# A change to a kernel

A Trainium2 kernel in raw Bass. Each change is traced through the code before it is run; then its result is given, and at the end why.

## The inputs

The reference program's inputs, by name, type and shape:

~~~text
x: float32 [50000, 64]
src: int32 [50000]
dst: int32 [50000]
edge_attr_64: float32 [50000, 64]
edge_type_2: int32 [50000]
L0_gnn_weight: float32 [64, 64]
L0_gnn_bias: float32 [64]
L1_gnn_W: float32 [128, 64]
L1_gnn_b: float32 [64]
L2_gnn_W_l: float32 [64, 256]
L2_gnn_b_l: float32 [256]
L2_gnn_W_r: float32 [64, 256]
L2_gnn_b_r: float32 [256]
L2_gnn_W_e: float32 [64, 256]
L2_gnn_att: float32 [4, 64]
L2_gnn_bias: float32 [64]
L2_gnn_gamma: float32 [64]
L2_gnn_beta: float32 [64]
L3_gnn_W0: float32 [2, 64, 64]
L3_gnn_Ws0: float32 [64, 64]
L3_gnn_b0: float32 [64]
L3_gnn_W1: float32 [2, 64, 64]
L3_gnn_Ws1: float32 [64, 64]
L3_gnn_b1: float32 [64]
L3_gnn_W2: float32 [2, 64, 64]
L3_gnn_Ws2: float32 [64, 64]
L3_gnn_b2: float32 [64]
~~~

## The kernel

This version passes the check below. Parts that the changes do not touch are left out, as marked.

~~~python
import concourse.bass as bass
from concourse import mybir
from contextlib import ExitStack
P = 128
F = 64
HEADS = 4
HF = HEADS * F
HS = 7
BODY = 2 * HS
NBLK = 4
NEG = -1.0e30
SKIP = 2 ** 20
WT = HS + 1
WR = WT * P
SPLIT = 5
BAND = 2
FRONT = P
# ... lines 18 to 22 left out
def build_gnn(nc, a, out):
# ... lines 24 to 28 left out
    NP = T * P
    R = T // NBLK
    GI = T // BODY
    NS = T // HS
# ... lines 33 to 37 left out
    dst_all = scratch("dst_rows", (ER,))
    dst_rows = dst_all[FRONT:ER]
    node_h = scratch("node_h", (NP, F))
    node_g = scratch("node_g", (NP, F))
# ... lines 42 to 46 left out
    type_all = scratch("type_rows", (ER,))
# ... lines 48 to 50 left out
    dst_win = scratch("dst_win", (NS * WR,))
    type_win = scratch("type_win", (NS * WR,))
# ... lines 53 to 58 left out
    gat_rows = scratch("gat_rows", (F, NP))
# ... lines 60 to 63 left out
    tiles = lambda ap: ap.rearrange("(t p) f -> p t f", p=P)
    ctx = ExitStack()
    with ctx:
        sb = lambda name, shape, dt=f32: ctx.enter_context(nc.sbuf_tensor(name, shape, dt))
        sem = lambda name: ctx.enter_context(nc.semaphore(name))
        bank = [ctx.enter_context(nc.psum_tensor(f"bank{i}", [P, 512], f32)) for i in range(8)]
        ident = sb("ident", [P, P])
        x_sb = sb("x_sb", [P, T, F])
# ... lines 72 to 75 left out
        dst_f, is_last, prev_f, norm, rs_send, upd_scale, inv_cnt = (per_tile[:, k, :] for k in range(1, 8))
# ... lines 77 to 79 left out
        eps = sb("eps", [P, 1])
# ... lines 81 to 213 left out
                    def body(i, first):
                        for s in range(2):
                            A.mul(low[:, s, :], dig[:, 1, bass.ds(i * BODY + s * HS, HS)], -1.0)
                            act.drain()
                            for t in range(SPLIT):
                                A.activation(dist[:, t, :], iota_b[:, :], ACT.Abs, bias=low[:, s, t:t + 1], scale=1.0)
                            act.drain()
                            if not first:
                                act.wait_ge(counted, 2 * i + s - 1)
                            A.activation(lo[:, s, 0, 0:SPLIT, :], dist[:, :, :], ACT.Relu, bias=onesP[:, 0:1], scale=-1.0).then_inc(oh_low, 1)
# ... lines 224 to 288 left out
                    def body(i, first):
                        for s in range(2):
                            if not first:
                                dve.wait_ge(counted, 2 * i + s - 1)
                            for t in range(HS):
                                for j in range(2):
                                    g = i * BODY + s * HS + t
                                    ins = v.tensor_scalar(hi[:, s, j, t, :], iota_b[:, 0:HI], dig[:, 2 * j, bass.ds(g, 1)], None, ALU.is_equal)
                                    if j == 1 or t >= SPLIT:
                                        ins = v.tensor_scalar(lo[:, s, j, t, :], iota_b[:, :], dig[:, 2 * j + 1, bass.ds(g, 1)], None, ALU.is_equal)
                            ins.then_inc(oh, 1)
# ... lines 300 to 346 left out
                    def body(i, first):
                        for s in range(2):
                            pe.wait_ge(oh, 2 * i + s + 1)
                            pe.wait_ge(oh_low, 2 * i + s + 1)
                            for t in range(HS):
                                for j in range(2):
                                    for k in range(2):
                                        ins = nc.tensor.matmul(bank[4 + j][0:R, k * 256:(k + 1) * 256], hi[:, s, j, t, k * R:(k + 1) * R],
                                                               lo[:, s, j, t, :], start=False, stop=False)
                            ins.then_inc(counted, 1)
# ... lines 357 to 452 left out
                    def body(i, first, last):
                        if uses_gather:
                            gather(i, 1, first)
                        scatter(i, 0)
                        if uses_gather and not last:
                            gather(i + 1, 0, False)
                        scatter(i, 1)
# ... lines 460 to 528 left out
                    def body(i, first, last):
                        for s in range(2):
                            pe.wait_ge(built[s], i + 1)
                            if direct:
                                pe.wait_ge(gathered[s], PER * (i + 1))
                            if kind == "wide":
                                pe.wait_ge(side_in[s], side_total(i, s, last))
                            if not direct:
                                pe.wait_ge(msg_ok[s], i + 1)
                            tile_sums(i, s, 0, first)
                            for t in range(HS):
                                if t + 1 < HS:
                                    tile_sums(i, s, t + 1, first)
                                tile_carry(i, s, t, first)
# ... lines 543 to 549 left out
                    def body(i, first):
                        for s in range(2):
                            if kind == "gat":
                                act.wait_ge(exp_in[s], i + 1)
                                nc.scalar.activation(ex[:, s, :, :], ex[:, s, :, :], ACT.Exp).then_inc(exp_ok[s], 1)
                            if not first:
                                act.wait_ge(scat[s], PER * i)
                            for t in range(HS):
                                act.wait_ge(sums_ok, i * BODY + s * HS + t + 1)
                                nc.scalar.copy(tot[:, s, t, :], bank[t][:, 0:W]).then_inc(tot_ok, 1)
# ... lines 560 to 610 left out
                    def body(i, first):
                        for s in range(2):
                            at = bass.ds((i * BODY + s * HS) * P, HS * P)
                            tl = bass.ds(i * BODY + s * HS, HS)
                            pool.wait_ge(h_ok[s], i + 1)
                            if scaled is not None:
                                pool.wait_ge(g_ok[s], i + 1)
                            pool.sem_inc(go, 1)
                            if kind == "conv":
                                pool.dma_start(tiles(node_h[at, :]), h[:, s, :, :]).then_inc(stored[s], 16)
                            if scaled is not None:
                                pool.dma_start(tiles(node_g[at, :]), g[:, s, :, :]).then_inc(stored[s], 16)
                            else:
                                pool.dma_start(tiles(node_g[at, :]), h[:, s, :, :]).then_inc(stored[s], 16)
# ... lines 625 to 799 left out
        def edge_scores(tag):
            with nc.cleanup_on_exit(), ExitStack() as c, nc.Block() as block:
                tb = lambda name, shape, dt=f32: c.enter_context(nc.sbuf_tensor(tag + name, shape, dt))
                sm = lambda name: nc.alloc_semaphore(tag + name)
# ... lines 804 to 819 left out
                    def body(i, first):
                        for s in range(2):
                            attributes(i, s, first)
                            sp.wait_ge(gathered[s], PER * (i + 1))
                            sp.dma_start(tiles(edge_h[bass.ds((i * BODY + s * HS) * P, HS * P), :]), cat[:, s, :, 0:F]).then_inc(kept[s], 16)
# ... lines 825 to 937 left out
        def edge_rows(tag):
            with nc.cleanup_on_exit(), ExitStack() as c, nc.Block() as block:
                tb = lambda name, shape, dt=f32: c.enter_context(nc.sbuf_tensor(tag + name, shape, dt))
                sm = lambda name: nc.alloc_semaphore(tag + name)
# ... lines 942 to 997 left out
                def _(pe):
# ... lines 999 to 1016 left out
                    def own_rows(n):
# ... lines 1018 to 1020 left out
                        for k, (t0, t1) in enumerate(PAIRS):
# ... lines 1022 to 1024 left out
                            for t in range(t0, t1):
                                to = z_bank(g)[:, (t - t0) * HF:(t - t0 + 1) * HF]
# ... lines 1027 to 1029 left out
                    def edge_tiles(n):
# ... lines 1031 to 1033 left out
                        for k, (t0, t1) in enumerate(PAIRS):
                            g = block_no(n, EDGE, k)
                            pe.wait_ge(lz_ok, g - 3)
                            for t in range(t0, t1):
                                to = z_bank(g)[:, (t - t0) * HF:(t - t0 + 1) * HF]
# ... lines 1039 to 1085 left out
                def _(dve):
# ... lines 1087 to 1097 left out
                    def scores(n, kind):
                        leaky(n, kind)
                        to = (amax, alpha)[kind][:, n * HS:(n + 1) * HS, :]
# ... lines 1101 to 1108 left out
        def segment_max(tag, windows):
            with nc.cleanup_on_exit(), ExitStack() as c, nc.Block() as block:
                tb = lambda name, shape, dt=f32: c.enter_context(nc.sbuf_tensor(tag + name, shape, dt))
                sm = lambda name: nc.alloc_semaphore(tag + name)
# ... lines 1113 to 1122 left out
                nxt_in, x_ok, lasts_ok, exp_ok, x_out = (sm(n) for n in ("nxt_in", "x_ok", "lasts_ok", "exp_ok", "x_out"))
                key_in, turned, ends_ok, ends_out, e_in, em_ok, em_out, back_in, m_ok, backT = (
# ... lines 1125 to 1176 left out
                def _(dve):
# ... lines 1178 to 1199 left out
                    L = 2 * T
# ... lines 1201 to 1237 left out
        def attend(tag):
            with nc.cleanup_on_exit(), ExitStack() as c, nc.Block() as block:
                tb = lambda name, shape, dt=f32: c.enter_context(nc.sbuf_tensor(tag + name, shape, dt))
                sm = lambda name: nc.alloc_semaphore(tag + name)
                two = lambda name: [sm(f"{name}{s}") for s in range(2)]
# ... lines 1243 to 1248 left out
                loaded, scaled, turned, copied, z_ok, y_ok, z_used, d_ok, e_ok, agg_ok, aT, aT_copied, prod, o_ok, stored, stat, used, first_z, stat_end, go = (
# ... lines 1250 to 1257 left out
                    def body(i, first):
                        for s in range(2):
                            at = bass.ds((i * BODY + s * HS) * P, HS * P)
                            if not first:
                                sp.wait_ge(used, 2 * i + s - 1)
                            sp.dma_start(cat[:, s, :, 0:F], tiles(node_g[at, :])).then_inc(loads[s], 16)
                            sp.dma_start(cat[:, s, :, F:2 * F], tiles(sums_w[at, F:2 * F])).then_inc(loads[s], 16)
                            sp.dma_start(sums[:, s, :, :], tiles(sums_a[at, :])).then_inc(loads[s], 16)
# ... lines 1266 to 1404 left out
        def variance(tag):
            with nc.cleanup_on_exit(), ExitStack() as c, nc.Block() as block:
                tb = lambda name, shape, dt=f32: c.enter_context(nc.sbuf_tensor(tag + name, shape, dt))
                sm = lambda name: nc.alloc_semaphore(tag + name)
                o = tb("o", [P, 2, HS, F]); dev = tb("dev", [P, 2, HS, F]); sq = tb("sq", [P, 2, HS, F]); var = tb("var", [P, 2, F])
                o_in = [sm(f"o_in{s}") for s in range(2)]
                dev_ok, sq_ok, summed, done, v_ok, sd_ok = (sm(n) for n in ("dev_ok", "sq_ok", "summed", "done", "v_ok", "sd_ok"))
                @block.sync
                def _(sp):
                    def body(i, first):
                        for s in range(2):
                            if not first:
                                sp.wait_ge(dev_ok, 2 * i + s - 1)
                            sp.dma_start(o[:, s, :, :], tiles(gat_out[bass.ds((i * BODY + s * HS) * P, HS * P), :])).then_inc(o_in[s], 16)
# ... lines 1419 to 1424 left out
                    def body(i, first):
                        for s in range(2):
                            dve.wait_ge(o_in[s], 16 * (i + 1))
                            if not first:
                                dve.wait_ge(sq_ok, 2 * i + s - 1)
                            v.tensor_tensor(dev[:, s, :, :], o[:, s, :, :], mu[:, :].unsqueeze(1).to_broadcast((P, HS, F)), ALU.subtract)
                            v.drain()
                            v.tensor_tensor(dev[:, s, :, :], dev[:, s, :, :], real[:, bass.ds(i * BODY + s * HS, HS)].unsqueeze(2).to_broadcast((P, HS, F)), ALU.mult).then_inc(dev_ok, 1)
# ... lines 1433 to 1443 left out
                    def body(i, first):
                        for s in range(2):
                            act.wait_ge(dev_ok, 2 * i + s + 1)
                            if not first:
                                act.wait_ge(summed, 2 * i + s - 1)
                            nc.scalar.activation(sq[:, s, :, :], dev[:, s, :, :], ACT.Square).then_inc(sq_ok, 1)
# ... lines 1450 to 1462 left out
        def plan():
            with nc.cleanup_on_exit(), ExitStack() as c, nc.Block() as block:
                tb = lambda name, shape, dt=f32: c.enter_context(nc.sbuf_tensor("pl_" + name, shape, dt))
                sm = lambda name: nc.alloc_semaphore("pl_" + name)
# ... lines 1467 to 1474 left out
                def _(sp):
                    blk = lambda lo: dst_rows[lo:lo + NP].rearrange("(b r p) -> r b p", r=R, p=P)
                    for to, lo in ((key, 0), (nxt, 1)):
                        sp.dma_start(to[:, :].rearrange("r (b p) -> r b p", p=P), blk(lo)).then_inc(keys_in, 16)
                    sp.wait_ge(inv_sb, 1)
                    for k, to in enumerate((inv_row, upd_row)):
                        sp.dma_start(to.rearrange("(b r p) -> r b p", r=R, p=P), invr[:, k, :].rearrange("r (b p) -> r b p", p=P)).then_inc(inv_out, 16)
# ... lines 1482 to 1496 left out
                def _(dve):
# ... lines 1498 to 1513 left out
                    begin = slots(first[:, :])[:, :, 0]
# ... lines 1515 to 1549 left out
        def window_numbers():
            with nc.cleanup_on_exit(), ExitStack() as c, nc.Block() as block:
                tb = lambda name, shape, dt=f32: c.enter_context(nc.sbuf_tensor("wn_" + name, shape, dt))
                sm = lambda name: nc.alloc_semaphore("wn_" + name)
# ... lines 1554 to 1559 left out
                def _(sp):
                    for j, of in enumerate((dst_win, type_win)):
                        sp.dma_start(winr[:, j, :, :], of.rearrange("(g n p) -> n g p", g=NG, p=P)).then_inc(wins_in, 16)
# ... lines 1563 to 1573 left out
                def _(dve):
# ... lines 1575 to 1585 left out
                    for q in range(BAND):
                        v.tensor_tensor(ids[:, :, :, q], winT[:, :, q:q + HS], at, ALU.subtract)
        def clear_sums():
            with nc.cleanup_on_exit(), ExitStack() as c, nc.Block() as block:
                zero = c.enter_context(nc.sbuf_tensor("cl_zero", [P, 28 * F], f32))
                ready, zeroed = nc.alloc_semaphore("cl_ready"), nc.alloc_semaphore("cl_zeroed")
# ... lines 1592 to 1604 left out
        def normalise(dve, j, s, tl, xn, bs, ln, var_ok, sd_ok, ln_ok, conv, meanwhile=None):
            v = nc.vector
            L = lambda r: ln[:, s, r, :]
            for t in range(HS):
                v.bn_stats(bs[:, s, t, :], xn[:, s, t, :])
            v.drain()
            v.tensor_tensor(L(0), bs[:, s, :, 1], bs[:, s, :, 4], ALU.add)
            v.tensor_tensor(L(1), bs[:, s, :, 1], bs[:, s, :, 4], ALU.subtract)
            v.tensor_tensor(L(2), bs[:, s, :, 2], bs[:, s, :, 5], ALU.add)
            v.drain()
            v.tensor_tensor(L(1), L(1), L(1), ALU.mult)
            v.drain()
            v.scalar_tensor_tensor(L(3), L(1), F / 4.0, L(2), ALU.mult, ALU.add).then_inc(var_ok[s], 1)
            if meanwhile is not None:
                meanwhile()
            dve.wait_ge(sd_ok[s], j + 1)
            v.reciprocal(L(5), L(4))
            v.drain()
            ins = v.scalar_tensor_tensor(L(6), L(0), -0.5, L(5), ALU.mult, ALU.mult)
            if conv:
                v.drain()
# ... lines 1626 to 1720 stand in the diff
                sm = lambda name: nc.alloc_semaphore(tag + name)
                two = lambda name: [sm(f"{name}{s}") for s in range(2)]
                typed, conv, sage = kind == "typed", kind == "conv", kind == "sage"
                final = typed and k == 2
                norms = not typed
                M = F if sage else 2 * F
                win = tb("win", [P, 2, WT, F]) if typed else None
                msg = tb("msg", [P, 2, WT, M])
                S = tb("S", [P, 2, BAND * HS, P])
                own = None if conv else tb("own", [P, 2, HS + 1, 2 * F if sage else F])
                Wpad = tb("Wpad", [2 * F, 2, F]) if typed else None
                inv_r = None if typed else tb("inv_r", [P, 2, HS * P])
                aT = tb("aT", [P, 2, HS * P])
                loopT = aT
                hT = tb("hT", [P, 2, (HS + 1) // 2 * P]) if typed else None
                o = tb("o", [P, 2, HS, F])
                xn = lent(alpha, 2 * HS * F, lambda shape: tb("xn", shape)); h = lent(amax, 2 * HS * F, lambda shape: tb("h", shape))
                g = tb("g", [P, 2, HS, F]) if conv else None
                bs = tb("bs", [P, 2, HS, 6]); ln = tb("ln", [P, 2, 8, HS])
                win_in, S_ok, msg_ok = two("win_in"), two("S_ok"), two("msg_ok")
                agg_ok, aT_ok, loop_ok, loop_out, prod, o_free = two("agg_ok"), two("aT_ok"), two("loop_ok"), two("loop_out"), two("prod"), two("o_free")
                x_ok, x_kept, var_ok, sd_ok, ln_ok, h_ok, stored, go = two("x_ok"), two("x_kept"), two("var_ok"), two("sd_ok"), two("ln_ok"), two("h_ok"), two("stored"), sm("go")
                n_win = {"conv": 1, "sage": 2, "typed": 1}[kind]
                inv_in = two("inv_in")
                scaled = two("scaled")
# ... lines 1746 to 1749 left out
                rows_in = two("rows_in")
# ... lines 1751 to 1765 left out
                def _(sp):
# ... lines 1767 to 1769 left out
                    def windows(n):
                        j, s = n // 2, n % 2
                        begin = nc.sync.value_load(starts[0:1, n:n + 1], min_val=0, max_val=FRONT + NP)
# ... lines 1773 to 1777 left out
                        if conv:
                            sp.dma_start(msg[:, s, :, F:2 * F], tiles(attr_all[bass.ds(begin, WR), :])).then_inc(win_in[s], 16)
# ... lines 1780 to 1788 left out
                        to = win[:, s, :, :] if typed else msg[:, s, :, 0:F]
                        sp.dma_start(to, tiles(edge_all[bass.ds(begin, WR), :])).then_inc(rows_in[s], 16)
                    def factors(n):
# ... lines 1792 to 1794 left out
                        of, rows = (inv_row, slice(F, 2 * F)) if conv else (upd_row, slice(0, F))
                        sp.dma_start(inv_r[rows, s, :], of[n * HS * P:(n + 1) * HS * P].rearrange("(o n) -> o n", o=1).to_broadcast((F, HS * P))).then_inc(inv_in[s], 16)
# ... lines 1797 to 1810 left out
                def _(pe):
                    def sums(j, s, first):
# ... lines 1813 to 1823 left out
                        pe.sem_inc(go, 1)
                        for b, (t0, t1) in enumerate(CH):
                            for t in range(t0, t1):
                                col = slice((t - t0) * P, (t - t0 + 1) * P)
                                to = bank[2 * s + b][0:M, col]
# ... lines 1829 to 1838 left out
                    def products(j, s, first):
# ... lines 1840 to 1844 left out
                        pe.sem_inc(go, 1)
# ... lines 1846 to 1860 left out
                    def body(j, first, last):
                        sums(j, 1, first)
                        products(j, 0, first)
                        if not last:
                            sums(j + 1, 0, False)
                        products(j, 1, first)
# ... lines 1867 to 1871 left out
                def _(act):
# ... lines 1873 to 1883 left out
                    def rows_out(j, s, first):
# ... lines 1885 to 1916 left out
                        elif isinstance(j, int) and j == GI - 1 and j * BODY + s * HS + HS > FULL:
                            to = FULL - (j * BODY + s * HS)
# ... lines 1919 to 1925 left out
                    def body(j, first, last):
                        evacuate(j, 1, first)
                        rows_out(j, 0, first)
                        if not last:
                            evacuate(j + 1, 0, False)
                        rows_out(j, 1, first)
# ... lines 1932 to 1935 left out
                    for s in range(2):
                        n = FULL - ((GI - 1) * BODY + s * HS)
                        last = 1 if n >= HS else (1 if n > 0 else 0) + (1 if REM else 0)
# ... lines 1939 to 1942 left out
                def _(dve):
# ... lines 1944 to 1976 left out
                    def update(j, s, first):
                        tl = bass.ds(j * BODY + s * HS, HS)
# ... lines 1979 to 2010 left out
                        def body(j, first, last):
                            for s in range(2):
                                if not last:
                                    matrices(j + 1, s, False)
                                update(j, s, first)
# ... lines 2016 to 2043 left out
        def attention_weights():
            with nc.cleanup_on_exit(), ExitStack() as c, nc.Block() as block:
# ... lines 2046 to 2048 left out
                zeroed, loaded = nc.alloc_semaphore("aw_zeroed"), nc.alloc_semaphore("aw_loaded")
# ... lines 2050 to 2088 left out
        def attention(tag):
            with nc.cleanup_on_exit(), ExitStack() as c, nc.Block() as block:
                tb = lambda name, shape, dt=f32: c.enter_context(nc.sbuf_tensor(tag + name, shape, dt))
                sm = lambda name: nc.alloc_semaphore(tag + name)
                two = lambda name: [sm(f"{name}{s}") for s in range(2)]
                E8 = 2 * HEADS
                MW = HF + E8
                ACT_TILES = 4
# ... lines 2097 to 2105 left out
                M = carve(early, [P, 2, WT, MW]); own = carve(early, [P, 2, HS, F])
# ... lines 2107 to 2124 left out
                def _(sp):
                    def load(n):
                        s = n % 2
                        begin = nc.sync.value_load(starts[0:1, n:n + 1], min_val=0, max_val=FRONT + NP)
                        at = slice(n * HS * P, (n + 1) * HS * P)
                        if n >= 2:
                            sp.wait_ge(M_ok, n - 1)
                        sp.dma_start(win[:, s, :, :], tiles(edge_all[bass.ds(begin, WR), :])).then_inc(win_in[s], 16)
                        if n >= 2:
                            sp.wait_ge(sums_ok, NB * (n - 1))
                        sp.dma_start(M[:, s, :, HF:MW], tiles(exp_all[bass.ds(begin, WR), :])).then_inc(ex_in[s], 16)
                        if n >= 2:
                            sp.wait_ge(scaled, NB * (n - 1))
                        sp.dma_start(own[:, s, :, :], tiles(node_g[at, :])).then_inc(own_in[s], 16)
                    def store(n):
                        sp.wait_ge(o_ok, 2 * n + 2)
                        sp.dma_start(gat_rows[:, n * HS * P:(n + 1) * HS * P], oT[:, :]).then_inc(stored, 16)
# ... lines 2142 to 2207 left out
                def _(act):
                    A = nc.scalar
                    def exps(n):
                        act.wait_ge(d_ok, n + 1)
# ... lines 2212 to 2220 left out
                    def turned(n):
                        for k, (b, q, to) in enumerate(TURNS):
# ... lines 2223 to 2226 left out
                            A.copy(aggT[:, q, t0 * P:t1 * P], bank[to][:, 0:(t1 - t0) * P]).then_inc(aT_read, 1)
                    def outputs(n):
                        if n >= 1:
                            act.wait_ge(stored, 16 * n)
                            act.wait_ge(stat_ok, n)
                        for b, (t0, t1) in enumerate(CH):
                            act.wait_ge(out_made, 2 * n + b + 1)
                            A.activation(oT[:, t0 * P:t1 * P], bank[5 + b][0:F, 0:(t1 - t0) * P], ACT.Identity, bias=o_col[:, 0:1], scale=1.0 / HEADS).then_inc(o_ok, 1)
# ... lines 2235 to 2245 left out
                    act.wait_ge(var_ok, 1)
                    A.activation(mv[:, 2:3], mv[:, 1:2], ACT.Sqrt, bias=eps[0:F, 0:1]).then_inc(sd_ok, 1)
                @block.vector
                def _(dve):
                    v = nc.vector
                    def matrices(n):
# ... lines 2252 to 2254 left out
                        v.tensor_tensor(S[:, s, :, :], node_id[:, :].unsqueeze(1).to_broadcast((P, BAND * HS, P)),
                                        edge_id[:, n * BAND * HS:(n + 1) * BAND * HS].unsqueeze(2).to_broadcast((P, BAND * HS, P)), ALU.is_equal).then_inc(S_ok, 1)
                    def messages(n):
# ... lines 2258 to 2260 left out
                        v.tensor_tensor(M[:, s, :, 0:HF].rearrange("p t (h f) -> p t h f", h=HEADS), win[:, s, :, :].unsqueeze(2).to_broadcast((P, WT, HEADS, F)),
                                        M[:, s, :, HF:HF + HEADS].unsqueeze(3).to_broadcast((P, WT, HEADS, F)), ALU.mult).then_inc(M_ok, 1)
                    def differences(n):
                        tl = slice(n * HS, (n + 1) * HS)
# ... lines 2265 to 2272 left out
                        v.tensor_tensor(d[:, 1, :, :], amax[:, tl, :], mm[:, :, :], ALU.subtract).then_inc(d_ok, 1)
                    def weights(n):
# ... lines 2275 to 2281 left out
                        v.tensor_tensor(cc[:, :, :, :], d[:, :, :, :], den[:, 0:1, :, :].to_broadcast((P, 2, HS, HEADS)), ALU.mult).then_inc(c_ok, 1)
                    def moments(n):
# ... lines 2284 to 2291 left out
                        v.sem_inc(stat_ok, 1)
                    def scale(n):
                        s = n % 2
                        dve.wait_ge(own_in[s], 16 * (n // 2 + 1))
                        k = HS - ACT_TILES
                        v.tensor_tensor(mine[:, ACT_TILES:HS, :, :], own[:, s, ACT_TILES:HS, :].unsqueeze(2).to_broadcast((P, k, HEADS, F)),
                                        cc[:, 1, ACT_TILES:HS, :].unsqueeze(3).to_broadcast((P, k, HEADS, F)), ALU.mult)
# ... lines 2299 to 2313 left out
                    for n in range(NS):
# ... lines 2315 to 2320 left out
                        scale(n)
# ... lines 2322 to 2324 left out
                    moments(NS - 2)
                    moments(NS - 1)
                    used = 2 * NS if N - (NS - 1) * HS * P > HS * P // 2 else 2 * NS - 1
                    v.bn_aggr(mv[:, 0:2], stats[:, 0:used, :].rearrange("p k c -> p (k c)"))
                    v.drain()
                    v.sem_inc(var_ok, 1)
                    dve.wait_ge(sd_ok, 1)
                    v.reciprocal(mv[:, 3:4], mv[:, 2:3])
                    v.drain()
                    v.tensor_tensor(bn_col[:, 0:1], bn_col[:, 0:1], mv[:, 3:4], ALU.mult)
                    v.drain()
                    v.tensor_tensor(mv[:, 2:3], mv[:, 0:1], bn_col[:, 0:1], ALU.mult)
                    v.drain()
                    v.tensor_tensor(bn_col[:, 1:2], bn_col[:, 1:2], mv[:, 2:3], ALU.subtract)
        def batch_norm(tag):
# ... lines 2340 to 2427 stand in the diff
        first_norm("n0")
        window_numbers()
        regular = nc.values_load(fast[0:1, 0:1], min_val=0, max_val=1)
        with nc.If(regular):
            layer("l0", "conv", node_g, node_g2)
            layer("l1", "sage", node_g2, node_g)
            edge_rows("fs")
            segment_max("fm", True)
            attention("fa")
            batch_norm("fb")
            for k in range(3):
                layer(f"l{3 + k}", "typed", (node_g, node_g2, node_g)[k], (node_g2, node_g, None)[k], k)
        with nc.Else():
            clear_sums()
            edge_sums("e0", "wide", 2 * F, sums_w)
# ... lines 2443 to 2458 left out
def kernel(**inputs):
# ... lines 2460 to 2470 left out
    rows = -(-shape[0] // (P * 2 * BODY)) * 2 * BODY * P
    turned = np.zeros((F, rows), np.float32)
    turned[:, 0:shape[0]] = np.asarray(inputs["edge_attr_64"]).T
    arrays["in_edge_attr_T"] = turned
# ... lines 2475 to 2477 left out
~~~

## The check

Each version is built for the chip and then run in the instruction-level simulator with its race detector on. The run must end, and the outputs must be finite and agree with the reference within bounds. A version can fail by a data race, a semaphore race, a deadlock, NaN or inf, wrong values, a read of memory that it has not written, or a refusal by the build. The simulator fills memory that was never written with NaN and refuses most reads of bytes that still belong to an earlier tile.

## Change 1, to the kernel above

~~~diff
--- before.py
+++ after.py
@@ -1626,95 +1626,101 @@
                 v.tensor_tensor(L(0), L(5), rs_send[:, tl], ALU.mult)
                 ins = v.tensor_tensor(L(1), L(6), rs_send[:, tl], ALU.mult)
             ins.then_inc(ln_ok[s], 1)
+        def row_statistics(v, bs, ln, rows_of, mean_ok, var_ok):
+            L = lambda r: ln[:, r, :]
+            for t in range(BODY):
+                v.bn_stats(bs[:, t, :], rows_of(t))
+            v.drain()
+            v.tensor_tensor(L(0), bs[:, :, 1], bs[:, :, 4], ALU.add)
+            v.tensor_tensor(L(1), bs[:, :, 1], bs[:, :, 4], ALU.subtract)
+            v.tensor_tensor(L(2), bs[:, :, 2], bs[:, :, 5], ALU.add)
+            v.drain()
+            v.tensor_scalar(L(7), L(0), 0.5, None, ALU.mult).then_inc(mean_ok, 1)
+            v.tensor_tensor(L(1), L(1), L(1), ALU.mult)
+            v.drain()
+            v.scalar_tensor_tensor(L(3), L(1), F / 4.0, L(2), ALU.mult, ALU.add).then_inc(var_ok, 1)
         def first_norm(tag):
             with nc.cleanup_on_exit(), ExitStack() as c, nc.Block() as block:
                 tb = lambda name, shape, dt=f32: c.enter_context(nc.sbuf_tensor(tag + name, shape, dt))
-                two = lambda name: [nc.alloc_semaphore(f"{tag}{name}{s}") for s in range(2)]
-                g = tb("g", [P, 2, HS, F]); bs = tb("bs", [P, 2, HS, 6]); ln = tb("ln", [P, 2, 8, HS])
-                var_ok, sd_ok, ln_ok, g_ok, stored, go = two("var_ok"), two("sd_ok"), two("ln_ok"), two("g_ok"), two("stored"), nc.alloc_semaphore(tag + "go")
-                copied, copied2 = nc.alloc_semaphore(tag + "copied"), nc.alloc_semaphore(tag + "copied2")
+                sm = lambda name: nc.alloc_semaphore(tag + name)
+                ACT_TILES = 9
+                REST = BODY - ACT_TILES
+                g = tb("g", [P, 2, BODY, F]); d = tb("d", [P, 2, REST, F])
+                bs = tb("bs", [P, 2, BODY, 6]); ln = tb("ln", [P, 2, 8, BODY])
+                mean_ok, var_ok, sd_ok, ln_ok, d_ok, g_act, g_dve, copied = (sm(n) for n in ("mean_ok", "var_ok", "sd_ok", "ln_ok", "d_ok", "g_act", "g_dve", "copied"))
+                stored = [sm(f"stored{s}") for s in range(2)]
                 window = lambda ap, at: ap[bass.ds(at, WR)].rearrange("(q p) -> q p", p=P)
+                tiles_of = lambda j: slice(j * BODY, (j + 1) * BODY)
                 @block.gpsimd
                 def _(pool):
-                    with nc.gpsimd.Fori(0, NS) as n:
-                        begin = nc.gpsimd.value_load(starts[0:1, bass.ds(n, 1)], min_val=0, max_val=FRONT + NP)
-                        pool.dma_start(window(type_win, n * WR), window(type_all, begin)).then_inc(copied2, 16)
-                    pool.wait_ge(copied2, 16 * NS)
+                    for j in range(GI):
+                        s = j % 2
+                        pool.wait_ge(mean_ok, j + 1)
+                        if j >= 2:
+                            pool.wait_ge(g_dve, j - 1)
+                        nc.gpsimd.tensor_tensor(d[:, s, :, :], x_sb[:, j * BODY + ACT_TILES:(j + 1) * BODY, :],
+                                                ln[:, s, 7, ACT_TILES:].unsqueeze(2).to_broadcast((P, REST, F)), ALU.subtract).then_inc(d_ok, 1)
                 @block.sync
                 def _(sp):
-                    with nc.sync.Fori(0, NS) as n:
-                        begin = nc.sync.value_load(starts[0:1, bass.ds(n, 1)], min_val=0, max_val=FRONT + NP)
-                        for to, of in ((dst_win, dst_all),):
+                    def windows(n):
+                        begin = nc.sync.value_load(starts[0:1, n:n + 1], min_val=0, max_val=FRONT + NP)
+                        for to, of in ((dst_win, dst_all), (type_win, type_all)):
                             sp.dma_start(window(to, n * WR), window(of, begin)).then_inc(copied, 16)
-                    sp.wait_ge(copied, 16 * NS)
+                    for j in range(GI):
+                        windows(2 * j)
+                        windows(2 * j + 1)
+                        sp.wait_ge(g_act, j + 1)
+                        sp.wait_ge(g_dve, j + 1)
+                        sp.dma_start(tiles(node_g[j * BODY * P:(j + 1) * BODY * P, :]), g[:, j % 2, :, :]).then_inc(stored[j % 2], 16)
+                    sp.wait_ge(copied, 32 * NS)
+                    for s in range(2):
+                        sp.wait_ge(stored[s], 16 * (GI // 2))
                 @block.scalar
                 def _(act):
                     A = nc.scalar
-                    def root(j, s):
-                        act.wait_ge(var_ok[s], j + 1)
-                        A.activation(ln[:, s, 4, :], ln[:, s, 3, :], ACT.Sqrt, bias=eps[:, 0:1], scale=1.0 / F).then_inc(sd_ok[s], 1)
-                    def rows(j, s, first):
-                        act.wait_ge(ln_ok[s], j + 1)
-                        if not first:
-                            act.wait_ge(stored[s], 16 * j)
-                            A.sem_inc(go, 1)
-                        for t in range(HS):
-                            ins = A.activation(g[:, s, t, :], x_sb[:, bass.ds(j * BODY + s * HS + t, 1), :].rearrange("p o f -> p (o f)"),
-                                               ACT.Relu, bias=ln[:, s, 1, t:t + 1], scale=ln[:, s, 0, t:t + 1])
-                        ins.then_inc(g_ok[s], 1)
-                        act.wait_ge(g_ok[s], j + 1)
-                        A.sem_inc(go, 1)
-                        act.dma_start(tiles(node_g[bass.ds((j * BODY + s * HS) * P, HS * P), :]), g[:, s, :, :]).then_inc(stored[s], 16)
-                    def body(j, first, last):
-                        root(j, 1)
-                        rows(j, 0, first)
-                        if not last:
-                            root(j + 1, 0)
-                        rows(j, 1, first)
-                    root(0, 0)
-                    body(0, True, False)
-                    with A.Fori(1, GI - 1) as j:
-                        body(j, False, False)
-                    body(GI - 1, False, True)
-                    for s in range(2):
-                        act.wait_ge(stored[s], 16 * GI)
+                    def root(j):
+                        act.wait_ge(var_ok, j + 1)
+                        A.activation(ln[:, j % 2, 4, :], ln[:, j % 2, 3, :], ACT.Sqrt, bias=eps[:, 0:1], scale=1.0 / F).then_inc(sd_ok, 1)
+                    def rows(j):
+                        s = j % 2
+                        act.wait_ge(ln_ok, j + 1)
+                        if j >= 2:
+                            act.wait_ge(stored[s], 16 * (j // 2))
+                        for t in range(ACT_TILES):
+                            ins = A.activation(g[:, s, t, :], x_sb[:, j * BODY + t, :], ACT.Relu, bias=ln[:, s, 6, t:t + 1], scale=ln[:, s, 5, t:t + 1])
+                        ins.then_inc(g_act, 1)
+                    root(0)
+                    for j in range(GI):
+                        if j + 1 < GI:
+                            root(j + 1)
+                        rows(j)
                 @block.vector
                 def _(dve):
                     v = nc.vector
-                    L = lambda s, r: ln[:, s, r, :]
-                    def variances(j, s):
-                        for t in range(HS):
-                            v.bn_stats(bs[:, s, t, :], x_sb[:, bass.ds(j * BODY + s * HS + t, 1), :].rearrange("p o f -> p (o f)"))
+                    L = lambda j, r: ln[:, j % 2, r, :]
+                    def variances(j):
+                        if j >= 2:
+                            dve.wait_ge(g_act, j - 1)
+                        row_statistics(v, bs[:, j % 2, :, :], ln[:, j % 2, :, :], lambda t: x_sb[:, j * BODY + t, :], mean_ok, var_ok)
+                    def scales(j):
+                        dve.wait_ge(sd_ok, j + 1)
+                        v.reciprocal(L(j, 4), L(j, 4))
                         v.drain()
-                        v.tensor_tensor(L(s, 7), bs[:, s, :, 1], bs[:, s, :, 4], ALU.add)
-                        v.tensor_tensor(L(s, 2), bs[:, s, :, 1], bs[:, s, :, 4], ALU.subtract)
-                        v.tensor_tensor(L(s, 3), bs[:, s, :, 2], bs[:, s, :, 5], ALU.add)
+                        v.tensor_tensor(L(j, 5), L(j, 4), norm[:, tiles_of(j)], ALU.mult)
                         v.drain()
-                        v.tensor_tensor(L(s, 2), L(s, 2), L(s, 2), ALU.mult)
-                        v.drain()
-                        v.scalar_tensor_tensor(L(s, 3), L(s, 2), F / 4.0, L(s, 3), ALU.mult, ALU.add).then_inc(var_ok[s], 1)
-                    def scales(j, s, first):
-                        tl = bass.ds(j * BODY + s * HS, HS)
-                        dve.wait_ge(sd_ok[s], j + 1)
-                        v.reciprocal(L(s, 5), L(s, 4))
-                        v.drain()
-                        if not first:
-                            dve.wait_ge(g_ok[s], j)
-                            v.sem_inc(go, 1)
-                        v.tensor_tensor(L(s, 0), L(s, 5), norm[:, tl], ALU.mult)
-                        v.drain()
-                        v.scalar_tensor_tensor(L(s, 1), L(s, 7), -0.5, L(s, 0), ALU.mult, ALU.mult).then_inc(ln_ok[s], 1)
-                    def body(j, first, last):
-                        variances(j, 1)
-                        scales(j, 0, first)
-                        if not last:
-                            variances(j + 1, 0)
-                        scales(j, 1, first)
-                    variances(0, 0)
-                    body(0, True, False)
-                    with v.Fori(1, GI - 1) as j:
-                        body(j, False, False)
-                    body(GI - 1, False, True)
+                        v.scalar_tensor_tensor(L(j, 6), L(j, 0), -0.5, L(j, 5), ALU.mult, ALU.mult).then_inc(ln_ok, 1)
+                    def rows(j):
+                        s = j % 2
+                        dve.wait_ge(d_ok, j + 1)
+                        if j >= 2:
+                            dve.wait_ge(stored[s], 16 * (j // 2))
+                        v.scalar_tensor_tensor(g[:, s, ACT_TILES:, :], d[:, s, :, :], 0.0, ln[:, s, 5, ACT_TILES:].unsqueeze(2).to_broadcast((P, REST, F)), ALU.max, ALU.mult).then_inc(g_dve, 1)
+                    variances(0)
+                    for j in range(GI):
+                        if j + 1 < GI:
+                            variances(j + 1)
+                        scales(j)
+                        rows(j)
         def layer(tag, kind, table_in, table_out, k=0):
             with nc.cleanup_on_exit(), ExitStack() as c, nc.Block() as block:
                 tb = lambda name, shape, dt=f32: c.enter_context(nc.sbuf_tensor(tag + name, shape, dt))
@@ -2340,88 +2346,116 @@
             with nc.cleanup_on_exit(), ExitStack() as c, nc.Block() as block:
                 tb = lambda name, shape, dt=f32: c.enter_context(nc.sbuf_tensor(tag + name, shape, dt))
                 sm = lambda name: nc.alloc_semaphore(tag + name)
-                two = lambda name: [sm(f"{name}{s}") for s in range(2)]
-                oT = tb("oT", [F, 2, HS * P]); rT = tb("rT", [F, 2, HS * P])
-                xn = tb("xn", [P, 2, HS, F]); h = tb("h", [P, 2, HS, F])
-                bs = tb("bs", [P, 2, HS, 6]); ln = tb("ln", [P, 2, 8, HS])
-                loaded, r_ok, turned, x_ok, x_kept, var_ok, sd_ok, ln_ok, h_ok, stored, go = (
-                    two("loaded"), two("r_ok"), two("turned"), two("x_ok"), two("x_kept"), two("var_ok"), two("sd_ok"), two("ln_ok"), two("h_ok"), two("stored"), sm("go"))
+                many = lambda name: [sm(f"{name}{s}") for s in range(2)]
+                ACT_TILES = 8
+                REST = BODY - ACT_TILES
+                oT = tb("oT", [F, 2, BODY * P]); rT = tb("rT", [F, 2, BODY * P])
+                h = tb("h", [P, 2, BODY, F]); d = tb("d", [P, 2, REST, F])
+                bs = tb("bs", [P, 2, BODY, 6]); ln = tb("ln", [P, 2, 8, BODY])
+                loaded, stored = many("loaded"), many("stored")
+                r_ok, turned, x_ok, mean_ok, var_ok, sd_ok, ln_ok, d_ok, h_act, h_dve = (
+                    sm(n) for n in ("r_ok", "turned", "x_ok", "mean_ok", "var_ok", "sd_ok", "ln_ok", "d_ok", "h_act", "h_dve"))
+                nodes_of = lambda j: slice(j * BODY * P, (j + 1) * BODY * P)
                 @block.sync
                 def _(sp):
-                    def body(j, first):
-                        for s in range(2):
-                            if not first:
-                                sp.wait_ge(r_ok[s], j)
-                            sp.dma_start(oT[:, s, :], gat_rows[:, bass.ds((j * BODY + s * HS) * P, HS * P)]).then_inc(loaded[s], 16)
-                    body(0, True)
-                    with nc.sync.Fori(1, GI) as j:
-                        body(j, False)
+                    def load(j):
+                        if j >= 2:
+                            sp.wait_ge(r_ok, j - 1)
+                        sp.dma_start(oT[:, j % 2, :], gat_rows[:, nodes_of(j)]).then_inc(loaded[j % 2], 16)
+                    def store(j):
+                        sp.wait_ge(h_act, j + 1)
+                        sp.wait_ge(h_dve, j + 1)
+                        sp.dma_start(tiles(node_g[nodes_of(j), :]), h[:, j % 2, :, :]).then_inc(stored[j % 2], 16)
+                    load(0)
+                    load(1)
+                    for j in range(GI):
+                        if j + 2 < GI:
+                            load(j + 2)
+                        store(j)
+                    for s in range(2):
+                        sp.wait_ge(stored[s], 16 * (GI // 2))
                 @block.gpsimd
                 def _(pool):
-                    with nc.gpsimd.Fori(0, GI) as j:
-                        for s in range(2):
-                            pool.wait_ge(x_ok[s], j + 1)
-                            nc.gpsimd.tensor_copy(x_sb[:, bass.ds(j * BODY + s * HS, HS), :], xn[:, s, :, :]).then_inc(x_kept[s], 1)
+                    for j in range(GI):
+                        s = j % 2
+                        pool.wait_ge(mean_ok, j + 1)
+                        if j >= 2:
+                            pool.wait_ge(h_dve, j - 1)
+                        nc.gpsimd.tensor_tensor(d[:, s, :, :], x_sb[:, j * BODY + ACT_TILES:(j + 1) * BODY, :],
+                                                ln[:, s, 7, ACT_TILES:].unsqueeze(2).to_broadcast((P, REST, F)), ALU.subtract).then_inc(d_ok, 1)
                 @block.tensor
                 def _(pe):
-                    def body(j, first):
-                        for s in range(2):
-                            pe.wait_ge(r_ok[s], j + 1)
-                            if not first:
-                                pe.wait_ge(x_ok[s], j)
-                            pe.sem_inc(go, 1)
-                            for t in range(HS):
-                                ins = nc.tensor.transpose(bank[s][:, t * F:(t + 1) * F], rT[:, s, t * P:(t + 1) * P], ident[0:F, 0:F])
-                            ins.then_inc(turned[s], 1)
-                    body(0, True)
-                    with nc.tensor.Fori(1, GI) as j:
-                        body(j, False)
+                    for j in range(GI):
+                        s = j % 2
+                        pe.wait_ge(r_ok, j + 1)
+                        if j >= 2:
+                            pe.wait_ge(x_ok, j - 1)
+                        for t in range(BODY):
+                            ins = nc.tensor.transpose(bank[2 * s + t // HS][:, t % HS * F:(t % HS + 1) * F], rT[:, s, t * P:(t + 1) * P], ident[0:F, 0:F])
+                        ins.then_inc(turned, 1)
                 @block.scalar
                 def _(act):
                     A = nc.scalar
-                    def rows_out(j, s, first):
-                        act.wait_ge(var_ok[s], j + 1)
-                        A.activation(ln[:, s, 4, :], ln[:, s, 3, :], ACT.Sqrt, bias=eps[:, 0:1], scale=1.0 / F).then_inc(sd_ok[s], 1)
-                        act.wait_ge(ln_ok[s], j + 1)
-                        if not first:
-                            act.wait_ge(stored[s], 16 * j)
-                        for t in range(HS):
-                            ins = A.activation(h[:, s, t, :], xn[:, s, t, :], ACT.Relu, bias=ln[:, s, 6, t:t + 1], scale=ln[:, s, 5, t:t + 1])
-                        ins.then_inc(h_ok[s], 1)
-                        act.wait_ge(h_ok[s], j + 1)
-                        A.sem_inc(go, 1)
-                        act.dma_start(tiles(node_g[bass.ds((j * BODY + s * HS) * P, HS * P), :]), h[:, s, :, :]).then_inc(stored[s], 16)
-                    for s in range(2):
-                        rows_out(0, s, True)
-                    with A.Fori(1, GI) as j:
-                        for s in range(2):
-                            rows_out(j, s, False)
-                    for s in range(2):
-                        act.wait_ge(stored[s], 16 * GI)
+                    def affine(j):
+                        s = j % 2
+                        act.wait_ge(loaded[s], 16 * (j // 2 + 1))
+                        if j >= 2:
+                            act.wait_ge(turned, j - 1)
+                        A.activation(rT[:, s, :], oT[:, s, :], ACT.Relu, bias=bn_col[:, 1:2], scale=bn_col[:, 0:1]).then_inc(r_ok, 1)
+                    def root(j):
+                        act.wait_ge(var_ok, j + 1)
+                        A.activation(ln[:, j % 2, 4, :], ln[:, j % 2, 3, :], ACT.Sqrt, bias=eps[:, 0:1], scale=1.0 / F).then_inc(sd_ok, 1)
+                    def rows(j):
+                        s = j % 2
+                        act.wait_ge(ln_ok, j + 1)
+                        if j >= 2:
+                            act.wait_ge(stored[s], 16 * (j // 2))
+                        for t in range(ACT_TILES):
+                            ins = A.activation(h[:, s, t, :], x_sb[:, j * BODY + t, :], ACT.Relu, bias=ln[:, s, 6, t:t + 1], scale=ln[:, s, 5, t:t + 1])
+                        ins.then_inc(h_act, 1)
+                    affine(0)
+                    affine(1)
+                    root(0)
+                    for j in range(GI):
+                        if j + 2 < GI:
+                            affine(j + 2)
+                        if j + 1 < GI:
+                            root(j + 1)
+                        rows(j)
                 @block.vector
                 def _(dve):
                     v = nc.vector
-                    def affine(j, s, first):
-                        dve.wait_ge(loaded[s], 16 * (j + 1))
-                        if not first:
-                            dve.wait_ge(turned[s], j)
-                        v.tensor_scalar(rT[:, s, :], oT[:, s, :], bn_col[:, 0:1], bn_col[:, 1:2], ALU.mult, ALU.add).then_inc(r_ok[s], 1)
-                    def body(j, first, last):
-                        for s in range(2):
-                            tl = bass.ds(j * BODY + s * HS, HS)
-                            dve.wait_ge(turned[s], j + 1)
-                            if not first:
-                                dve.wait_ge(x_kept[s], j)
-                                dve.wait_ge(h_ok[s], j)
-                            v.scalar_tensor_tensor(xn[:, s, :, :], bank[s][:, 0:HS * F].rearrange("p (t f) -> p t f", t=HS), 0.0, x_sb[:, tl, :], ALU.max, ALU.add).then_inc(x_ok[s], 1)
-                            v.drain()
-                            normalise(dve, j, s, tl, xn, bs, ln, var_ok, sd_ok, ln_ok, False, None if last else lambda: affine(j + 1, s, False))
-                    for s in range(2):
-                        affine(0, s, True)
-                    body(0, True, False)
-                    with v.Fori(1, GI - 1) as j:
-                        body(j, False, False)
-                    body(GI - 1, False, True)
+                    L = lambda j, r: ln[:, j % 2, r, :]
+                    def added(j):
+                        dve.wait_ge(turned, j + 1)
+                        for b in range(2):
+                            at = slice(j * BODY + b * HS, j * BODY + (b + 1) * HS)
+                            ins = v.tensor_tensor(x_sb[:, at, :], bank[2 * (j % 2) + b][:, 0:HS * F].rearrange("p (t f) -> p t f", t=HS), x_sb[:, at, :], ALU.add)
+                        ins.then_inc(x_ok, 1)
+                        v.drain()
+                    def variances(j):
+                        if j >= 2:
+                            dve.wait_ge(h_act, j - 1)
+                        row_statistics(v, bs[:, j % 2, :, :], ln[:, j % 2, :, :], lambda t: x_sb[:, j * BODY + t, :], mean_ok, var_ok)
+                    def scales(j):
+                        dve.wait_ge(sd_ok, j + 1)
+                        v.reciprocal(L(j, 5), L(j, 4))
+                        v.drain()
+                        v.scalar_tensor_tensor(L(j, 6), L(j, 0), -0.5, L(j, 5), ALU.mult, ALU.mult).then_inc(ln_ok, 1)
+                    def rows(j):
+                        s = j % 2
+                        dve.wait_ge(d_ok, j + 1)
+                        if j >= 2:
+                            dve.wait_ge(stored[s], 16 * (j // 2))
+                        v.scalar_tensor_tensor(h[:, s, ACT_TILES:, :], d[:, s, :, :], 0.0, ln[:, s, 5, ACT_TILES:].unsqueeze(2).to_broadcast((P, REST, F)), ALU.max, ALU.mult).then_inc(h_dve, 1)
+                    added(0)
+                    variances(0)
+                    for j in range(GI):
+                        if j + 1 < GI:
+                            added(j + 1)
+                            variances(j + 1)
+                        scales(j)
+                        rows(j)
         prepare()
         attention_weights()
         plan()
~~~

### Trace

1. Hunks in the diff's order.
   - `row_statistics` is new. It writes `bs` and rows 0, 1, 2, 7, 3 of one `ln` slot and raises `mean_ok` and `var_ok`.
   - `first_norm` is unrolled over GI bodies of 14 tiles. `g`, `bs` and `ln` have two slots, and `d` [P,2,5,F] is new. GpSimd subtracts the mean, ACT makes tiles 0 to 8 and DVE tiles 9 to 13. SP makes all window copies and the stores. The semaphores become single counters plus `stored[0..1]`.
   - `batch_norm` is also unrolled. `oT` and `rT` are [F,2,1792], `xn` goes, `d` is [P,2,6,F], and banks 0 to 3 are used. ACT applies the affine with Relu, and DVE adds into `x_sb` in place. The GpSimd copy goes.

2. Arithmetic. `bn_stats` gives two half means and two half sums. L0 is the sum of the means and L7 = 0.5·L0 is the mean. L3 = L1²·F/4 + L2, and the root scales it by 1/F, as `normalise` does. In `first_norm`, L5 = norm/sd and L6 = -0.5·L0·L5, so ACT gives Relu(L5·x + L6). DVE gives max(x - mean, 0)·L5. These agree when L5 is not negative; the removed code multiplied by the same `norm` inside Relu. Does a negative `norm` occur? Its writer is left out; a degree normaliser that feeds square-root scaling is not expected to be negative. In `batch_norm`, L5 = 1/sd is positive, so the two forms agree.

3. Drains in `row_statistics`. The `bn_stats` results are drained before L0, L1 and L2, and these are drained before L7 and L1·L1. L7 writes row 7 and the square writes row 1, so they are disjoint. A drain precedes L3. In `scales`, reciprocal, drain, L5, drain, L6 covers every read. In `rows`, L5 lies behind a drain, and L6 is not read by DVE.

4. `first_norm` slot reuse, with j = 2 as the example. `variances(2)` waits `g_act >= 1`, so ACT has finished reading L5 and L6 of body 0. It overwrites L7, which GpSimd read for body 0. Is that ordered? DVE's `rows(0)` comes earlier in its program and waited `d_ok >= 1`, which GpSimd's body 0 raises. Row 3 was read by `root(0)`, and `scales(0)` waited `sd_ok >= 1`. `root(2)` overwrites row 4 after `var_ok >= 3`, raised after `scales(0)` and several drains. Every row has an edge.

5. `d` and `g`. GpSimd's body 2 waits `g_dve >= 1`, so DVE has read d slot 0. ACT and DVE `rows(2)` both wait `stored[0] >= 16`, and SP's store 0 needs `g_act >= 1` and `g_dve >= 1`. Could store 2 help meet that wait? It needs `g_act >= 3` and `g_dve >= 3`, both raised after the two waits, so only one DMA on each `stored[s]` is in flight. Tiles 0:9 and 9:14 are disjoint.

6. End of `first_norm`. `stored[s]` must reach 16·(GI//2), which covers all stores only for an even GI. `R = T // NBLK` splits T in four blocks, `GI = T // BODY` in fourteens, and rows are padded to `2 * BODY * P`. T is therefore a multiple of 28 and GI is even. `copied` gets two DMAs of 16 per window, so the total is 32·NS, and only the total is waited on. The removed GpSimd type copy is replaced by the second pair in `windows`, so `type_win` still has a writer before `window_numbers()`.

7. `first_norm` progress. DVE runs variances 0 and 1 unguarded, ACT runs roots 0 and 1 and rows 0, and GpSimd runs body 0. `variances(2)` then finds `g_act = 1`. In the last trip the `j + 1 < GI` tests skip both the root and the variance. No cycle appears. The unrolled `value_load` on sync has the form that `attention` uses in `load(n)`.

8. `batch_norm` inputs. `load(2)` waits `r_ok >= 1`, so `oT` slot 0 is free. `affine(2)` waits `loaded[0] >= 32`; load 2 is issued only after `affine(0)` has passed its wait for 16, so the loads do not mix. `affine(2)` waits `turned >= 1` before it overwrites `rT` slot 0. ACT now reads `bn_col`, whose last write ends DVE's program in `attention` with no drain or increment. Is it ordered across blocks? The old DVE read had only the `loaded` wait in front of it, and the new blocks reuse SBUF on all engines, so the passing structure needs completion and a barrier at block exit. The exit code itself is not printed; this is an inference from that reuse, not a printed line.

9. PSUM. Body j uses banks 2s and 2s+1, columns up to 7·64 = 448 of 512. PE at j = 2 waits `x_ok >= 1`, raised by the second of the two adds of body 0. PE writes banks 2 and 3 while DVE reads 0 and 1, so no bank is shared. The transposes do not accumulate. Each DVE add has one PSUM input, which the Trainium skill's PSUM page allows. GpSimd operands are `x_sb`, `ln` and `d`, all in SBUF.

10. `x_sb`. `added(j)` writes 14 tiles and drains, `bn_stats` reads them, and GpSimd and ACT follow `mean_ok` and `ln_ok`. Bodies use disjoint tiles, so `added(j+1)` does not touch what ACT reads for body j. The old max(.,0) + x is now Relu before the transpose, which gives the same values.

11. `batch_norm` cycle test at ACT trip j: affine(j+2), root(j+1), rows(j). affine(j+2) needs load(j+2), which needs `r_ok >= j+1` (done) and SP past store(j-1). That store needs ACT and DVE rows(j-1). DVE rows(j-1) follows `added(j)`, `variances(j)` and `scales(j-1)`. These need PE body j, hence `affine(j)`, then `h_act >= j-1` and root(j-1). All are earlier on ACT. `variances(j+1)` needs `h_act >= j`, also earlier. `d_ok` for body j-1 needs `mean_ok >= j` and `h_dve >= j-2`. No cycle. In trip 0, `added(1)` needs `affine(1)`, which ACT issues before `root(0)`.

12. `batch_norm` slot reuse. `ln` follows step 4 with `h_act`, `d` is guarded by `h_dve >= j-1`, and `h` by `stored`. `variances` overwrites L7 after `rows(j-2)` waited for `d_ok`.

13. Space. `batch_norm` takes 14336 + 14336 + 7168 + 3072 + 672 + 896 = 40480 bytes per partition. A typed `layer` in the same context takes win 4096, msg 8192, S 14336, own 4096, aT 7168, hT 4096 and o 3584, about 45.5 KB before the small tiles, and it fits. `first_norm` grows by under 7 KB to 11296 bytes.

14. Weighing. No fault was met. The riskiest new access is GpSimd's read of `ln` row 7 against the rewrite two bodies later, closed by `dve.wait_ge(d_ok, j + 1)` in `rows`. Next is ACT's read of `bn_col` across the block exit, which rests on the inference in step 8. The forecast is that the version passes.

Verdict before the run: it passes the check (chance of passing: 88 in 100).

### Result

The version passed the check. It also gave the right result on a Trainium2 chip.

## Why change 1 passed

A near version failed with a semaphore race:

~~~text
SemaphoreRace: SP (I-1826) waits for semaphore $106 n0g_ok >= 54, which can be met by DVE (I-3160) (incremented it to 53), Activation (I-2210) (incremented it to 54) and also by DVE (I-3160) (incremented it to 53), DVE (I-3170) (incremented it to 55): on hardware the wait may pass after either.
~~~

From that version to this one (the hunks that bear on the fault; 6 others are left out):

~~~diff
--- before.py
+++ after.py
@@ -1648,5 +1648,5 @@
                 g = tb("g", [P, 2, BODY, F]); d = tb("d", [P, 2, REST, F])
                 bs = tb("bs", [P, 2, BODY, 6]); ln = tb("ln", [P, 2, 8, BODY])
-                mean_ok, var_ok, sd_ok, ln_ok, d_ok, d_read, g_ok, copied = (sm(n) for n in ("mean_ok", "var_ok", "sd_ok", "ln_ok", "d_ok", "d_read", "g_ok", "copied"))
+                mean_ok, var_ok, sd_ok, ln_ok, d_ok, g_act, g_dve, copied = (sm(n) for n in ("mean_ok", "var_ok", "sd_ok", "ln_ok", "d_ok", "g_act", "g_dve", "copied"))
                 stored = [sm(f"stored{s}") for s in range(2)]
                 window = lambda ap, at: ap[bass.ds(at, WR)].rearrange("(q p) -> q p", p=P)
@@ -1658,5 +1658,5 @@
                         pool.wait_ge(mean_ok, j + 1)
                         if j >= 2:
-                            pool.wait_ge(d_read, j - 1)
+                            pool.wait_ge(g_dve, j - 1)
                         nc.gpsimd.tensor_tensor(d[:, s, :, :], x_sb[:, j * BODY + ACT_TILES:(j + 1) * BODY, :],
                                                 ln[:, s, 7, ACT_TILES:].unsqueeze(2).to_broadcast((P, REST, F)), ALU.subtract).then_inc(d_ok, 1)
@@ -1670,5 +1670,6 @@
                         windows(2 * j)
                         windows(2 * j + 1)
-                        sp.wait_ge(g_ok, 2 * (j + 1))
+                        sp.wait_ge(g_act, j + 1)
+                        sp.wait_ge(g_dve, j + 1)
                         sp.dma_start(tiles(node_g[j * BODY * P:(j + 1) * BODY * P, :]), g[:, j % 2, :, :]).then_inc(stored[j % 2], 16)
                     sp.wait_ge(copied, 32 * NS)
@@ -1688,5 +1689,5 @@
                         for t in range(ACT_TILES):
                             ins = A.activation(g[:, s, t, :], x_sb[:, j * BODY + t, :], ACT.Relu, bias=ln[:, s, 6, t:t + 1], scale=ln[:, s, 5, t:t + 1])
-                        ins.then_inc(g_ok, 1)
+                        ins.then_inc(g_act, 1)
                     root(0)
                     for j in range(GI):
@@ -1700,5 +1701,5 @@
                     def variances(j):
                         if j >= 2:
-                            dve.wait_ge(g_ok, 2 * (j - 1))
+                            dve.wait_ge(g_act, j - 1)
                         row_statistics(v, bs[:, j % 2, :, :], ln[:, j % 2, :, :], lambda t: x_sb[:, j * BODY + t, :], mean_ok, var_ok)
                     def scales(j):
@@ -1714,6 +1715,5 @@
                         if j >= 2:
                             dve.wait_ge(stored[s], 16 * (j // 2))
-                        v.scalar_tensor_tensor(g[:, s, ACT_TILES:, :], d[:, s, :, :], 0.0, ln[:, s, 5, ACT_TILES:].unsqueeze(2).to_broadcast((P, REST, F)), ALU.max, ALU.mult).then_inc(g_ok, 1)
-                        v.sem_inc(d_read, 1)
+                        v.scalar_tensor_tensor(g[:, s, ACT_TILES:, :], d[:, s, :, :], 0.0, ln[:, s, 5, ACT_TILES:].unsqueeze(2).to_broadcast((P, REST, F)), ALU.max, ALU.mult).then_inc(g_dve, 1)
                     variances(0)
                     for j in range(GI):
~~~

The easiest place to break was the join before SP stores a `g` slot made by two engines. ACT writes tiles 0 to 8 and DVE tiles 9 to 13. This version gives each writer its own counter, and SP waits `sp.wait_ge(g_act, j + 1)` and `sp.wait_ge(g_dve, j + 1)`.

The near version had both raise `g_ok`, with SP waiting `2 * (j + 1)`. The message names that wait at 54, so j = 26. DVE raised it to 53, Activation to 54 and DVE again to 55. The second DVE increment could stand in for Activation's, and the store could read tiles 0 to 8 too early. The message shows the race: an increment that a wait does not count must be ordered after the wait or after the increments that it counts, and DVE's increment to 55 was ordered after neither.

The code explains the place. Mid-loop, DVE's `variances(j + 2)` waited for both shares of body j. At the tail `if j + 1 < GI` skips that wait. ACT issues `root(j + 1)` before `rows(j)`, so DVE's last `rows` could precede ACT's previous one. This fits GI = 28, an inference.

The change also drops `v.sem_inc(d_read, 1)`, which followed the DVE read instead of riding on it. GpSimd now waits on `g_dve`, raised by the reading instruction. The message does not concern that line, and its effect alone was not run.

The trace in hindsight. Step 5 decided it: the store needs both `g_act` and `g_dve`, and both `rows(2)` wait for `stored[0] >= 16` before refilling the slot. It did not ask what one shared counter would allow, so the exact hazard shown by the near version went unnamed; separate waits close it all the same.

Steps 2, 6 and 8 rested partly on left-out lines: the sign of `norm`, an even GI and the block exit that orders `bn_col`. The pass shows no failure from these in the checked run, and the chip result was right too. It does not prove them for other inputs. The 40480 and 11296 bytes recount correctly.

To carry over. When two engines each fill part of a buffer that a third stores, check that each has its own counter, or that every later increment of a shared one is ordered after the wait or after the increments that the wait counts, and test the last trips, where a skipped wait may have been what kept a shared count unambiguous.
